# A change to a kernel

A Trainium2 kernel in raw Bass. Each change is traced through the code before it is run; then its result is given, and at the end why.

## The inputs

From the reference program:

~~~python
kernel_name = 'mk_adj_preln_d2_adj_r2_505a44'
~~~

The reference program's inputs, by name, type and shape:

~~~text
x: float32 [4096, 256]
adj: float32 [4096, 4096]
L0_gnn_weight: float32 [256, 256]
L0_gnn_bias: float32 [256]
L0_gnn_node_w: float32 [256, 1]
L0_gnn_edge_w: float32 [256, 256]
L1_gnn_W: float32 [256, 256]
~~~

## The kernel

This version passes the check below. Parts that the changes do not touch are left out, as marked.

~~~python
import math
from contextlib import ExitStack
import concourse.bass as bass
from concourse import mybir
P = 128
ALU = mybir.AluOpType
ACT = mybir.ActivationFunctionType
F32 = mybir.dt.float32
BF16 = mybir.dt.bfloat16
F16 = mybir.dt.float16
I32 = mybir.dt.int32
AX = mybir.AxisListType.X
RMAX = bass.bass_isa.ReduceOp.max
RADD = bass.bass_isa.ReduceOp.add
LN_EPS = 1e-5
EPS = 1e-10
CLIP = 1.0 - 1e-7
CLIP32 = 1.0 - 2.0 ** -23
ATCLIP = 0.5 * math.log((1.0 + CLIP32) / (1.0 - CLIP32))
NEG_BIG = -9000000000000000.0
GB = 4
SLOTS = 16
BPW = 3
TILES = 5
def gnn_program(nc, x, adj, weight, bias, node_w, edge_w, W1, out):
    N, D = x.shape
    NB = N // P
    NG = NB // GB
    assert NG % 2 == 0 and NG >= 4
    KD = D // P
    DY = D + 1
    DYP = DY + 3
    CH = 512
    NCH = N // CH
    WORK = 30240
    P0_AT = 23500
    KEY = 256
    BITS = N // KEY
    UNITS = 2
    UW = N // UNITS
    GT = GB * TILES
    EW = TILES * P
    EXP = 127 + 8
    MASK = -(1 << 23)
    TPC = CH // P
    table_h = nc.dram_tensor("table_h", [N, D], F32, kind="Internal").ap()
    table_y = nc.dram_tensor("table_y", [N, DYP], F32, kind="Internal").ap()
    rows = lambda t: t.rearrange("(b p) d -> p b d", p=P)
    x_r, out_r, th_r, ty_r = rows(x), rows(out), rows(table_h), rows(table_y)
    with ExitStack() as ctx:
        def sb(name, shape, dt=F32):
            return ctx.enter_context(nc.sbuf_tensor(name, shape, dt))
        def sem(name):
            return ctx.enter_context(nc.semaphore(name))
        bank = [ctx.enter_context(nc.psum_tensor(f"bank{i}", [P, CH], F32)) for i in range(8)]
# ... lines 56 to 61 left out
        GXW = 3 * D // 2
# ... lines 63 to 81 left out
        work = sb("work", [P, WORK])
        def arena(off, *shape, dt=F32):
            n = 1
            for s in shape:
                n *= s
            words = n if dt == F32 else (n + 1) // 2
            v = work[:, off:off + words]
            if dt != F32:
                v = v.bitcast(dt)
            if len(shape) == 2:
                v = v.rearrange("p (a b) -> p a b", a=shape[0])
            if len(shape) == 3:
                v = v.rearrange("p (a b c) -> p a b c", a=shape[0], b=shape[1])
            return v, off + words
        bar = sem("bar")
        bars = {}
        def barrier(eng):
            n = bars.get(eng, 0) + 1
            bars[eng] = n
            eng.drain().then_inc(bar, 1)
            eng.wait_ge(bar, 5 * n)
        def staged(eng, body, begun=0, rolled=True, beside=None):
            def step(n):
                stage = lambda d: (n - d, (n - d) % 2) if 0 <= n - d < NG else None
                body(stage(0), stage(1), stage(2), stage(3))
                if beside:
                    beside(n)
            if not rolled:
                for n in range(begun, NG + 3):
                    step(n)
# ... lines 112 to 118 left out
            for n in range(3 + (NG - 3) // 2 * 2, NG + 3):
                step(n)
        grp = lambda g: bass.ds(g * GB, GB) if not isinstance(g, int) else slice(g * GB, g * GB + GB)
        at = lambda b, n=1: bass.ds(b, n) if not isinstance(b, int) else slice(b, b + n)
        class Front:
            def __init__(self, t):
                self.var = sem(f"{t}_var")
                self.sqrt = sem(f"{t}_sqrt")
                self.rstd = sem(f"{t}_rstd")
                self.h = sem(f"{t}_h")
                self.t = sem(f"{t}_t")
                self.hT = sem(f"{t}_hT")
                self.prod = sem(f"{t}_prod")
                self.prod_used = sem(f"{t}_prod_used")
                self.all = [self.var, self.sqrt, self.rstd, self.h, self.t, self.hT, self.prod, self.prod_used]
# ... lines 134 to 152 left out
        def front_stats(d, f, src, g):
            for b in range(GB):
                d.bn_stats(stats[:, b, :], src[:, b, :])
            d.drain()
            for b in range(GB):
                d.bn_aggr(mv[:, b, :], stats[:, b, :])
            d.drain().then_inc(f.var, 1)
        def front_scale(d, f, g):
            d.wait_ge(f.sqrt, g + 1)
            d.reciprocal(rstd[:, :], std[:, :])
            d.drain()
            d.scalar_tensor_tensor(nmr[:, :], mv[:, :, 0], -1.0, rstd[:, :], ALU.mult, ALU.mult)
            d.drain().then_inc(f.rstd, 1)
        def front_std(a, f, g):
            a.wait_ge(f.var, g + 1)
            a.activation(std[:, :], mv[:, :, 1], ACT.Sqrt, bias=eps_t[:, 0:1])
            a.drain().then_inc(f.sqrt, 1)
        def front_norm(a, f, src, g, k):
            a.wait_ge(f.rstd, g + 1)
            a.wait_ge(f.t, GB * (g + 1))
            for b in range(GB):
                a.activation(hs[:, k, b, :], src[:, b, :], ACT.Relu, bias=nmr[:, b:b + 1],
                             scale=rstd[:, b:b + 1]).then_inc(f.h, 1)
        def front_transpose(t, f, g, k):
            t.wait_ge(f.hT, g + 1)
            for b in range(GB):
                t.wait_ge(f.h, GB * g + b + 1)
                for c in range(KD):
                    last = t.transpose(bank[b // 2][:, ((b % 2) * KD + c) * P:((b % 2) * KD + c + 1) * P],
                                       hs[:, k, b, c * P:(c + 1) * P], ident[:, :])
                last.then_inc(f.t, 1)
        def front_hT(d, f, g, k):
            d.wait_ge(f.prod, GB * (g + 1))
            for j in range(GB // 2):
                d.wait_ge(f.t, GB * (g + 2) + 2 * j + 2)
                d.tensor_copy(hT[:, k, 2 * j:2 * j + 2, :, :].rearrange("p b c n -> p (b c n)"), bank[j][:, :])
            d.drain().then_inc(f.hT, 1)
        def front_product(t, f, rhs, n, g, k):
            t.wait_ge(f.hT, g + 2)
            t.wait_ge(f.prod_used, g + 1)
            for b in range(GB):
                for c in range(KD):
                    last = t.matmul(bank[2 + b][:, 0:n], hT[:, k, b, c, :], rhs[:, c, 0:n],
                                    start=(c == 0), stop=(c == KD - 1))
                last.then_inc(f.prod, 1)
# ... lines 198 to 200 left out
        MEAN, VAR, STD, RSTD, NMR = (cs(k) for k in range(15, 20))
        BATCHES = ((0, 1, 2, 3), (4, 5, 6), (7,))
        span = lambda i: slice(BATCHES[i][0] * GB, BATCHES[i][-1] * GB + GB)
        def norm_stats(d, g):
            for b in range(GB):
                d.bn_stats(stats[:, b, :], x1[:, g * GB + b, :])
            d.drain()
            for b in range(GB):
                n = g * GB + b
                d.bn_aggr(col[:, 15:17, n:n + 1].rearrange("p a b -> p (a b)"), stats[:, b, :])
            d.drain()
        def norm_scale(d, f, i):
            d.wait_ge(f.sqrt, i + 1)
            d.reciprocal(RSTD[:, span(i)], STD[:, span(i)])
            d.drain()
            d.scalar_tensor_tensor(NMR[:, span(i)], MEAN[:, span(i)], -1.0, RSTD[:, span(i)], ALU.mult, ALU.mult)
            d.drain().then_inc(f.rstd, 1)
        def norm_root(a, f, i):
            a.wait_ge(f.var, i + 1)
            a.activation(STD[:, span(i)], VAR[:, span(i)], ACT.Sqrt, bias=eps_t[:, 0:1])
            a.drain().then_inc(f.sqrt, 1)
            a.wait_ge(f.rstd, i + 1)
        def norm_rows(a, f, g):
            for n in range(g * GB, g * GB + GB):
                a.activation(hsA[:, n, :], x1[:, n, :], ACT.Relu, bias=NMR[:, n:n + 1],
                             scale=RSTD[:, n:n + 1]).then_inc(f.h, 1)
        def norm_transposes(t, f, g):
            if g:
                t.wait_ge(f.hT, g)
            for b in range(GB):
                t.wait_ge(f.h, g * GB + b + 1)
                for c in range(KD):
                    last = t.transpose(bank[b // 2][:, ((b % 2) * KD + c) * P:((b % 2) * KD + c + 1) * P],
                                       hsA[:, g * GB + b, c * P:(c + 1) * P], ident[:, :])
                if b % 2:
                    last.then_inc(f.t, 1)
        def norm_columns(d, f, g):
            if g >= 2:
                d.wait_ge(f.prod, GB * (g - 1))
            for j in range(GB // 2):
                d.wait_ge(f.t, GB // 2 * g + j + 1)
                d.tensor_copy(hT[:, g % 2, 2 * j:2 * j + 2, :, :].rearrange("p b c n -> p (b c n)"), bank[j][:, :])
            d.drain().then_inc(f.hT, 1)
        def norm_squares(d, B, g):
            d.wait_ge(B.front.h, GB * (g + 1))
            for b in range(GB):
                n = g * GB + b
                d.tensor_tensor_reduce(out=fs[:, b, :], in0=hsA[:, n, :], in1=hsA[:, n, :], scale=1.0, scalar=0.0,
                                       op0=ALU.mult, op1=ALU.add, accum_out=S1[:, n:n + 1])
            d.drain().then_inc(B.sq1, 1)
# ... lines 251 to 284 left out
        A = {n: sem("ga_" + n) for n in (
            "hn", "staged", "stage_free", "setT", "setTc", "adj", "x", "done", "gT", "gTc", "scores",
            "masked", "max", "exp", "weights", "pt", "ptc", "agg", "aggc", "aggT", "aggTc", "proj")}
        def ga_sp(e):
            e.dma_start(hn, th_r).then_inc(A["hn"], 16)
            with e.Fori(0, NB) as i:
                e.wait_ge(A["done"], i + 1)
                e.dma_start(ad, adj[bass.ds(i * P, P), :]).then_inc(A["adj"], 16)
                e.dma_start(xr, x[bass.ds(i * P, P), :]).then_inc(A["x"], 16)
            e.wait_ge(A["done"], NB + 1)
        def ga_dve(d):
# ... lines 296 to 302 left out
            with d.Fori(0, NB) as i:
                d.wait_ge(A["adj"], 16 * (i + 1))
                d.tensor_scalar(em, ad, 0.0, NEG_BIG, ALU.is_le, ALU.mult)
                d.drain()
# ... lines 307 to 351 left out
                def add_chunk(c):
                    t.wait_ge(A["ptc"], NCH * i + c + 1)
                    for q in range(TPC):
                        n = c * TPC + q
                        last = t.matmul(bank[5][:, 0:D], pt[:, c % 2, q * P:(q + 1) * P], hn[:, n, :],
                                        start=(n == 0), stop=(n == NB - 1))
                    return last
                for c in range(NCH):
                    for q in range(TPC):
                        n = c * TPC + q
                        last = t.transpose(bank[3 + c % 2][:, q * P:(q + 1) * P], em[:, n * P:(n + 1) * P],
                                           ident[:, :])
                    last.then_inc(A["pt"], 1)
                    if c:
                        add_chunk(c - 1)
                add_chunk(NCH - 1).then_inc(A["agg"], 1)
                t.wait_ge(A["aggc"], i + 1)
                for k in range(KD):
                    last = t.transpose(bank[6][:, k * P:(k + 1) * P], ag[:, k * P:(k + 1) * P], ident[:, :])
                last.then_inc(A["aggT"], 1)
                t.wait_ge(A["aggTc"], i + 1)
                for k in range(KD):
                    last = t.matmul(bank[7][:, 0:D], agT[:, k, :], w0[:, k, :], start=(k == 0), stop=(k == KD - 1))
                last.then_inc(A["proj"], 1)
        def ga_act(a):
            a.sem_inc(A["setTc"], 1)
            with a.Fori(0, NB) as t:
                a.wait_ge(A["setT"], t + 1)
                for c in range(KD):
                    a.activation(hnT[:, c, bass.ds(t * P, P)], bank[2][:, c * P:(c + 1) * P], ACT.Copy)
                a.drain().then_inc(A["setTc"], 1)
            with a.Fori(0, NB) as i:
                a.wait_ge(A["gT"], i + 1)
                a.activation(gT.rearrange("p a b -> p (a b)"), bank[2][:, 0:D], ACT.Copy).then_inc(A["gTc"], 1)
                a.wait_ge(A["max"], i + 1)
                a.activation(em, em, ACT.Exp, bias=sc[:, 1:2], accum_out=sc[:, 2:3]).then_inc(A["exp"], 1)
                for c in range(NCH):
                    a.wait_ge(A["pt"], NCH * i + c + 1)
                    a.activation(pt[:, c % 2, :], bank[3 + c % 2][:, :], ACT.Copy).then_inc(A["ptc"], 1)
                a.wait_ge(A["agg"], i + 1)
                a.activation(ag, bank[5][:, 0:D], ACT.Copy).then_inc(A["aggc"], 1)
                a.wait_ge(A["aggT"], i + 1)
                a.activation(agT.rearrange("p a b -> p (a b)"), bank[6][:, 0:D], ACT.Copy).then_inc(A["aggTc"], 1)
        adu, o = arena(0, 2, UNITS, UW)
        abf, o = arena(o, UNITS, UW, dt=BF16)
        gat, o = arena(o, 2 * GT, D)
        gat = gat.rearrange("p (k n) d -> p k n d", k=2)
        wid, o = arena(o, BITS, P, dt=BF16)
        idb, o = arena(o, P, dt=BF16)
        iokb, o = arena(o, KEY, dt=BF16)
        upper, o = arena(o, P, dt=BF16)
        iow, o = arena(o, EW, dt=F16)
        iok, o = arena(o, KEY)
        posc, o = arena(o, TILES)
        t16, o = arena(o, 2, GB, SLOTS)
        ia, o = arena(o, GB, SLOTS)
        ib, o = arena(o, GB, SLOTS)
        wf, o = arena(o, GB, SLOTS)
        cf, o = arena(o, GB, SLOTS)
        tp, o = arena(o, GB, SLOTS)
        r1, o = arena(o, GB, SLOTS)
        e48, o = arena(o, GB, BPW * SLOTS)
        s16, o = arena(o, GB, SLOTS)
        nv, o = arena(o, 2, GB)
        nvb, o = arena(o, GB, dt=BF16)
        cnt, o = arena(o, 2, GB, UNITS)
        ends, o = arena(o, 2, GB)
        vt, o = arena(o, GB, 2 * SLOTS + 2, dt=F16)
        oh, o = arena(o, 2 * GT, SLOTS)
        oh = oh.rearrange("p (k n) s -> p k n s", k=2)
        rr, o = arena(o, GT)
        jt, o = arena(o, GT, SLOTS)
        jj, o = arena(o, GT)
        ixf, o = arena(o, 2, GT)
        ee, o = arena(o, 2, GT)
        es, o = arena(o, GB, SLOTS)
        sm, o = arena(o, 6, GB)
        pr, o = arena(o, GB, SLOTS)
        e3, o = arena(o, GT, 4, dt=BF16)
        m3, o = arena(o, GB, 4, dt=BF16)
        pe_, o = arena(o, GT)
        ot, o = arena(o, GT, P, dt=BF16)
        otp, o = arena(o, GT, P)
        am1, o = arena(o, GB, EW, dt=BF16)
        assert o <= WORK, o
        xr2 = xs
        flat = front[:, :, :].rearrange("p a n -> p (a n)")
        am = flat[:, 2 * GB * D:2 * GB * D + GB * EW].bitcast(BF16).rearrange("p (k b e) -> p k b e", k=2, b=GB)
        spare = flat[:, 2 * GB * D + GB * EW:]
        assert KEY == D
        key = fs[:, 0:2, :]
        aT = spare[:, 2 * KEY:2 * KEY + 2 * D].rearrange("p (k c n) -> p k c n", k=2, c=KD)
        low = spare[:, 2 * KEY + 2 * D:].bitcast(BF16)
        oe = low[:, 0:GT * 3 * SLOTS].rearrange("p (n q s) -> p n q s", q=3, s=SLOTS)
        zeros = low[:, GT * 3 * SLOTS:GT * 3 * SLOTS + GB * SLOTS]
# ... lines 447 to 456 left out
        L = {n: sem("fa_" + n) for n in (
            "conv",
            "pack",
            "key",
            "nv",
# ... lines 462 to 475 left out
            "pexp",
            "mx",
            "den",
            "less",
            "otp",
            "otp_act",
            "agg",
            "aggc",
            "proj",
            "x1",
            "flag1")}
        L["adj"] = [sem(f"fa_adj{n}") for n in range(2)]
        L["gat"] = [[sem(f"fa_gat{k}{b}") for b in range(GB)] for k in range(2)]
        def fast_constants(p):
            p.iota(iow, pattern=[[1, EW]], base=0, channel_multiplier=0, allow_small_or_imprecise_dtypes=True)
            p.iota(iok, pattern=[[1, KEY]], base=0, channel_multiplier=0, allow_small_or_imprecise_dtypes=True)
            p.drain()
            p.iota(posc, pattern=[[P, TILES]], base=0, channel_multiplier=1, allow_small_or_imprecise_dtypes=True)
            p.memset(wid, 0.0)
            p.tensor_copy(idb, ident[:, :])
            p.tensor_copy(iokb, iok)
            p.memset(upper, 1.0)
            p.memset(bad[:, :], 0.0)
            p.drain()
            for m in range(BITS):
                p.affine_select(out=wid[:, m, :], in_=wid[:, m, :], compare_op=ALU.not_equal, fill=float(KEY << m),
                                base=0, pattern=[[-1, P]], channel_multiplier=1)
            p.affine_select(out=upper, in_=upper, compare_op=ALU.is_gt, fill=0.0, base=0, pattern=[[1, P]],
                            channel_multiplier=-1)
            p.drain().then_inc(s_const, 1)
        def load_block(e, n, k):
            if isinstance(n, int) and n < 2:
                rows_n = adj[n * P:(n + 1) * P, :]
            else:
                e.wait_ge(L["conv"], UNITS * (n - 1))
                rows_n = adj[bass.ds(n * P, P), :]
            e.dma_start(adu[:, k, :, :].rearrange("p h n -> p (h n)"), rows_n).then_inc(L["adj"][k], 16)
        EARLY = GB + 2
        def fast_load(e):
            with e.Fori(0, (NB - EARLY) // 2) as j:
                for n in range(2):
                    load_block(e, 2 * j + EARLY + n, n)
        def unit_conv(a, g, k, u):
            b, h = u // UNITS, u % UNITS
            a.wait_ge(L["adj"][b % 2], 16 * (2 * g + b // 2 + 1))
            a.wait_ge(L["pack"], UNITS * GB * g + UNITS * b + h + 1)
            a.activation(abf[:, h, :], adu[:, b % 2, h, :], ACT.Copy,
                         accum_out=cnt[:, k, b, h:h + 1]).then_inc(L["conv"], 1)
        def early_act(a):
            def beside(n):
                if 1 <= n <= UNITS * GB:
                    unit_conv(a, 0, 0, n - 1)
                if n == NG + 2:
                    unit_conv(a, 1, 1, 0)
                    unit_conv(a, 1, 1, 1)
            return beside
        def fast_act(a):
            a.sem_inc(L["otc"], 1)
            def body(wd, ls, at_, ag_):
                def conv(u, group):
                    if group:
                        g, k = group
                        if u == 0 and not (isinstance(g, int) and g < 2):
                            a.wait_ge(L["nv"], g - 1)
                        unit_conv(a, g, k, u)
                ahead = (wd[0] + 1, 1 - wd[1]) if wd and not (isinstance(wd[0], int) and wd[0] + 1 >= NG) else None
                def ott(b):
                    if at_:
                        g, k = at_
                        if b == 0:
                            a.wait_ge(L["otp"], g + 1)
                        a.wait_ge(L["ott"], GB * g + b + 1)
                        a.activation(ot[:, b * TILES:(b + 1) * TILES, :],
                                     t6b[:, 0:EW].rearrange("p (q n) -> p q n", q=TILES),
                                     ACT.Copy).then_inc(L["otc"], 1)
                def aggregate(b):
                    if ag_:
                        g, k = ag_
                        a.wait_ge(L["agg"], GB * g + b + 2 * GB + 1)
                        a.wait_ge(L["proj"], GB * g + b + 1)
                        a.activation(aT[:, b % 2, :, :].rearrange("p c n -> p (c n)"), bank[4 + b % 2][:, 0:D],
                                     ACT.Copy).then_inc(L["aggc"], 1)
                if ls and not at_:
                    a.wait_ge(s_negmax, 1)
                    a.activation(natt[:, :], logit[:, :], ACT.Exp, bias=cs(1)[:, 1:2], accum_out=cs(0)[:, 2:3])
                    a.drain().then_inc(s_exp, 1)
                n = ag_[0] + 3 if ag_ and isinstance(ag_[0], int) else 0
                if n == NG + 2:
                    norm_root(a, bf.front, 1)
# ... lines 565 to 575 left out
                if n == NG + 2:
                    norm_rows(a, bf.front, 6)
                for u in range(2, UNITS * GB):
                    conv(u, wd)
                for b in (2, 3):
                    aggregate(b)
                if at_:
# ... lines 583 to 587 left out
                    a.drain().then_inc(L["den"], 1)
                conv(0, ahead)
                conv(1, ahead)
                if at_:
                    a.wait_ge(L["less"], g + 1)
# ... lines 593 to 595 left out
                    for n in range(BY_DVE, GT):
                        last = a.activation(otp[:, n, :], ot[:, n, :], ACT.Copy, scale=pe_[:, n:n + 1])
                    last.then_inc(L["otp_act"], 1)
            staged(a, body, 1)
# ... lines 600 to 611 left out
                                             bass.IndirectOffsetOnAxis(ix[:, k, n:n + 1], 0)) \
                            .then_inc(L["gat"][k][n // TILES], 16)
                    p.wait_ge(L["x1"], GB * g + GB)
                    p.dma_start(xr2[:, k, :, :], x_r[:, grp(g), :]).then_inc(L["x"], 16)
                    p.wait_ge(L["x"], 16 * (g + 1))
                    for b in range(GB):
                        p.tensor_tensor(xr2[:, k, b, :], xr2[:, k, b, :], bias_bc[:, :], ALU.add)
                    p.drain().then_inc(L["xb"], 1)
            staged(p, body, 1)
        ix = ixf.bitcast(I32)
        def fast_flag(p):
            p.wait_ge(L["flag1"], 1)
            p.partition_all_reduce(badc[:, 1:2], badc[:, 0:1], P, RMAX)
            p.drain()
            p.tensor_copy(flag[:, :], badc[:, 1:2])
            p.drain().then_inc(s_flag, 1)
        def general_path(eng, *parts):
            eng.wait_ge(s_flag, 1)
            f = eng.value_load(flag[0:1, 0:1], min_val=0, max_val=1)
            with eng.If(f > 0):
                for part in parts:
                    barrier(eng)
                    if part:
                        part(eng)
                eng.nop()
            with eng.Else():
                eng.nop()
        BY_DVE = GT - 10
        EB = (3, 4, 5)
        def unit_pack(t, g, u, banks):
            b, h = u // UNITS, u % UNITS
            into = bank[banks[b % 2]]
            if h == 0:
                t.wait_ge(L["key"], GB * g + b + 1)
                t.matmul(into[:, 0:KEY], idb, iokb, start=True, stop=False)
            t.wait_ge(L["conv"], UNITS * GB * g + UNITS * b + h + 1)
            for m in range(BITS // UNITS):
                mm = h * BITS // UNITS + m
                last = t.matmul(into[:, 0:KEY], wid[:, mm, :], abf[:, h, m * KEY:(m + 1) * KEY],
                                start=False, stop=(mm == BITS - 1))
            last.then_inc(L["pack"], 1)
        def early_pe(t):
            t.wait_ge(s_const, 1)
            t.sem_inc(L["pack"], UNITS)
            def beside(n):
                if 2 <= n <= UNITS * GB + 1:
                    unit_pack(t, 0, n - 2, (6, 7))
            return beside
        def fast_pe(t):
            t.sem_inc(L["agg"], 2 * GB)
            t.sem_inc(L["proj"], 2)
            def body(wd, ls, at_, ag_):
                def pack(u):
                    if wd:
                        unit_pack(t, wd[0], u, (0, 1))
                def proj(b):
                    if not ag_:
                        return
                    g, k = ag_
                    t.wait_ge(L["aggc"], GB * g + b + 1)
                    if b == 0:
                        t.wait_ge(L["x1"], GB * g + 2 * GB)
                    if b == 2 and at_:
                        t.wait_ge(L["otc"], GB * at_[0] + GB + 1)
                    for c in range(KD):
                        last = t.matmul(bank[7 - b // 2][:, b % 2 * D:(b % 2 + 1) * D], aT[:, b % 2, c, :], w0[:, c, :],
                                        start=(c == 0), stop=(c == KD - 1))
                    last.then_inc(L["proj"], 1)
                def ott(b):
                    if at_:
                        g, k = at_
                        if b == 0 and not ag_:
                            t.wait_ge(s_restfree, NG + 2)
                        if b == 0:
                            t.wait_ge(L["x1"], GB * g + GB)
                        t.wait_ge(L["otc"], GB * g + b + 1)
                        for q in range(TILES):
                            last = t.transpose(t6b[:, q * P:(q + 1) * P], am[:, k, b, q * P:(q + 1) * P], idb)
                        last.then_inc(L["ott"], 1)
# ... lines 691 to 708 left out
                if ls:
                    t.wait_ge(L["nv"], ls[0] + 1)
                    t.matmul(bank[2][:, 0:GB], upper, nvb, start=True, stop=True).then_inc(L["start"], 1)
                if ag_ and not (isinstance(ag_[0], int) and ag_[0] == 0):
                    t.wait_ge(L["aggc"], GB * ag_[0])
                for b in range(GB):
                    ott(b)
                    if b < GB - 1:
                        aggregate(b // 2, b % 2)
                if not at_:
                    pack(0)
                    pack(1)
                if ls:
                    g, k = ls
# ... lines 723 to 732 left out
                if at_:
                    pack(0)
                proj(1)
                if at_:
                    pack(1)
                if at_ and ag_:
                    t.wait_ge(L["aggc"], GB * ag_[0] + 2)
# ... lines 740 to 755 left out
                exp_g(0, GT // 4)
                pack(2)
                pack(3)
                exp_g(GT // 4, GT // 4 + 2)
                pack(4)
                pack(5)
                exp_g(GT // 4 + 2, GT // 2)
                pack(6)
                pack(7)
                if at_:
                    g, k = at_
# ... lines 767 to 781 left out
                if at_:
# ... lines 783 to 787 left out
                    last.then_inc(L["mx"], 1)
                    if isinstance(g, int) and g == NG - 1:
                        norm_transposes(t, bf.front, 0)
            staged(t, body, 1)
        def keys(d, g, k, pair, banks):
            bs = (2 * pair, 2 * pair + 1)
            d.wait_ge(L["pack"], UNITS * GB * g + UNITS * (2 * pair + 2) + UNITS)
            d.tensor_copy(ddum[:, :], eps_t[:, :])
            for b in bs:
                d.max(t16[:, k, b, 0:8], bank[banks[b % 2]][:, 0:KEY])
            d.drain()
            for b in bs:
                d.match_replace(key[:, b % 2, :], t16[:, k, b, 0:8], bank[banks[b % 2]][:, 0:KEY], -1.0) \
                    .then_inc(L["key"], 1)
            d.drain()
# ... lines 803 to 808 left out
            def beside(n):
                if n == 6:
                    keys(d, 0, 0, 0, (6, 7))
                if n == NG + 1:
                    keys(d, 0, 0, 1, (6, 7))
                if n == NG + 2:
                    d.drain()
                    d.tensor_reduce(cs(0)[:, 0:1], logit[:, :], AX, ALU.max)
                    d.drain().then_inc(s_red, 1)
                    edge_list(d, 0, 0, None)
            return beside
        def edge_list(d, g, k, at_):
# ... lines 821 to 825 left out
                if at_:
                    d.tensor_reduce(sm[:, 0, :], es, AX, ALU.max)
                then(d, d.tensor_scalar(ti, ti, KEY - 1, None, ALU.bitwise_and))
                if at_:
                    d.tensor_scalar(sm[:, 1, :], sm[:, 0, :], -1.0, None, ALU.mult)
                    d.tensor_copy(m3[:, :, 0], sm[:, 0, :])
                d.tensor_copy(cf, ti)
                if at_:
                    d.drain().then_inc(L["smax"], 1)
                    d.tensor_tensor(sm[:, 4, :], sm[:, 0, :], m3[:, :, 0], ALU.subtract)
                else:
                    d.drain()
                then(d, d.tensor_tensor(wf, t16[:, k, :, :], cf, ALU.subtract))
                if at_:
                    d.tensor_copy(m3[:, :, 1], sm[:, 4, :])
                then(d, d.tensor_scalar(tp.bitcast(I32), wf.bitcast(I32), MASK, None, ALU.bitwise_and))
                if at_:
                    d.tensor_tensor(m3[:, :, 2], sm[:, 4, :], m3[:, :, 1], ALU.subtract)
                    d.drain().then_inc(L["m3"], 1)
                for v in range(BPW):
                    if v + 1 < BPW:
                        d.tensor_tensor(r1, (wf, r1)[v > 0], tp, ALU.subtract)
                    then(d, d.tensor_tensor(e48[:, :, v * SLOTS:(v + 1) * SLOTS], tp, cf, ALU.add))
                    if v + 1 < BPW:
                        then(d, d.tensor_scalar(tp.bitcast(I32), r1.bitcast(I32), MASK, None, ALU.bitwise_and))
                for b in range(GB):
                    d.max(s16[:, b, 0:8], e48[:, b, :])
                d.drain()
                for b in range(GB):
                    d.match_replace(e48[:, b, :], s16[:, b, 0:8], e48[:, b, :], -1.0)
                d.drain()
                for b in range(GB):
                    d.max(s16[:, b, 8:16], e48[:, b, :])
                d.drain()
                d.tensor_scalar(wf, s16, float(KEY), None, ALU.is_ge)
                d.tensor_scalar(tw, s16.bitcast(I32), 23, None, ALU.logical_shift_right)
                d.tensor_reduce(alpha[:, grp(g)], cnt[:, k, :, :], AX, ALU.add)
                then(d, d.tensor_copy(ti, s16))
                d.tensor_reduce(nv[:, k, :], wf, AX, ALU.add)
                then(d, d.tensor_scalar(ti, ti, KEY - 1, None, ALU.bitwise_and))
                d.tensor_copy(nvb, nv[:, k, :])
                d.drain().then_inc(L["nv"], 1)
                d.tensor_tensor(sm[:, 5, :], alpha[:, grp(g)], nv[:, k, :], ALU.not_equal)
                d.tensor_scalar(vt[:, :, 0:SLOTS], tw, EXP, None, ALU.subtract)
                d.tensor_copy(vt[:, :, SLOTS:2 * SLOTS], ti)
                d.drain()
        def fast_dve(d):
            d.memset(zeros, 0.0)
            d.drain()
            d.sem_inc(L["otp"], 1)
            d.sem_inc(L["x1"], 2 * GB)
            bc = lambda v, shape, axis: v.unsqueeze(axis).broadcast_to(shape)
            def edges(g, k):
                d.wait_ge(L["start"], g + 1)
                then(d, d.tensor_copy(ends[:, 0, :], bank[2][:, 0:GB]))
                d.tensor_copy(vt[:, :, 2 * SLOTS:2 * SLOTS + 1].rearrange("p b o -> p (b o)"), ends[:, 0, :])
                d.tensor_copy(first_e[:, grp(g)], ends[:, 0, :])
                then(d, d.tensor_tensor(ends[:, 1, :], ends[:, 0, :], nv[:, k, :], ALU.add))
                d.tensor_copy(last_e[:, grp(g)], ends[:, 1, :])
                d.scalar_tensor_tensor(bad[:, grp(g)], ends[:, 1, :], float(EW), sm[:, 5, :], ALU.is_gt, ALU.max)
                for b in range(GB):
                    d.tensor_scalar(am1[:, b, :], iow, ends[:, 1, b:b + 1], None, ALU.is_lt)
                d.drain()
                for b in range(GB):
                    d.scalar_tensor_tensor(am[:, k, b, :], iow, ends[:, 0, b:b + 1], am1[:, b, :],
                                           ALU.is_ge, ALU.mult).then_inc(L["m"], 1)
                for v in range(2):
                    half = slice(v * GT // 2, (v + 1) * GT // 2)
                    sel = bank[2 + v][:, 0:33 * GT // 2].rearrange("p (n s) -> p n s", s=33)
                    d.wait_ge(L["v"], 2 * g + v + 1)
                    d.tensor_tensor(rr[:, half].rearrange("p (b q) -> p b q", q=TILES), bc(posc, [P, 2, TILES], 1),
                                    sel[:, :, 32].rearrange("p (b q) -> p b q", q=TILES), ALU.subtract)
                    d.tensor_copy(jt[:, half, :], sel[:, :, SLOTS:2 * SLOTS])
                d.drain()
                for v in range(2):
                    half = slice(v * GT // 2, (v + 1) * GT // 2)
                    sel = bank[2 + v][:, 0:33 * GT // 2].rearrange("p (n s) -> p n s", s=33)
                    d.scalar_tensor_tensor(jt[:, half, :], sel[:, :, 0:SLOTS], float(KEY), jt[:, half, :], ALU.mult,
                                           ALU.add)
                then(d, d.tensor_tensor(oh[:, k, :, :], bc(iok[:, 0:SLOTS], [P, GT, SLOTS], 1),
# ... lines 906 to 909 left out
                d.drain().then_inc(L["idx"], 1)
                d.tensor_copy(idx[:, bass.ds(g * GT, GT) if not isinstance(g, int) else slice(g * GT, g * GT + GT)],
                              ix[:, k, :])
            def dots(g, k, first, last):
# ... lines 914 to 926 left out
            def by_slot(g, k):
                d.drain()
                e, r = ee[:, 0, :], ee[:, 1, :]
                then(d, d.tensor_copy(e3[:, :, 0], e))
                d.tensor_tensor(pr, bc(iok[:, 0:SLOTS], [P, GB, SLOTS], 1),
                                bc(nv[:, k, :], [P, GB, SLOTS], 2), ALU.is_ge)
                then(d, d.tensor_tensor(r, e, e3[:, :, 0], ALU.subtract))
                then(d, d.tensor_copy(e3[:, :, 1], r))
                then(d, d.tensor_tensor(e3[:, :, 2], r, e3[:, :, 1], ALU.subtract))
                d.tensor_tensor(oe, bc(oh[:, k, :, :], [P, GT, 3, SLOTS], 2),
                                bc(e3[:, :, 0:3], [P, GT, 3, SLOTS], 3), ALU.mult)
                d.drain().then_inc(L["ohe"], 1)
            def row_max(g, k):
                d.wait_ge(L["es"], g + 1)
                then(d, d.scalar_tensor_tensor(es, pr, -1e30, es_sums, ALU.mult, ALU.add))
                then(d, d.tensor_reduce(sm[:, 0, :], es, AX, ALU.max))
                d.tensor_scalar(sm[:, 1, :], sm[:, 0, :], -1.0, None, ALU.mult)
                then(d, d.tensor_copy(m3[:, :, 0], sm[:, 0, :]))
                d.drain().then_inc(L["smax"], 1)
                then(d, d.tensor_tensor(sm[:, 4, :], sm[:, 0, :], m3[:, :, 0], ALU.subtract))
                then(d, d.tensor_copy(m3[:, :, 1], sm[:, 4, :]))
                d.tensor_tensor(m3[:, :, 2], sm[:, 4, :], m3[:, :, 1], ALU.subtract)
                d.drain().then_inc(L["m3"], 1)
# ... lines 950 to 963 left out
            def new_x(g, k, b):
                d.wait_ge(L["xb"], g + 1)
                d.wait_ge(L["proj"], GB * g + b // 2 * 2 + 4)
                d.scalar_tensor_tensor(x1[:, at(g * GB + b), :],
                                       bank[7 - b // 2][:, b % 2 * D:(b % 2 + 1) * D], sm[:, 3, b:b + 1],
                                       xr2[:, k, b, :], ALU.mult, ALU.add).then_inc(L["x1"], 1)
            def body(wd, ls, at_, ag_):
                if ls and not at_:
                    d.wait_ge(s_all, 1)
                    d.tensor_scalar(cs(1)[:, 1:2], cs(1)[:, 0:1], -1.0, None, ALU.mult)
                    d.drain().then_inc(s_negmax, 1)
                if ls and not at_:
                    for k in (0, 1):
                        d.wait_ge(s_th[k], 16 * NG // 2)
                if ls:
                    edges(*ls)
                if at_ and not ag_:
                    d.wait_ge(s_all, 2)
                    d.reciprocal(cs(1)[:, 3:4], cs(1)[:, 2:3])
                    d.drain()
                    d.tensor_scalar(natt[:, :], natt[:, :], cs(1)[:, 3:4], None, ALU.mult)
                n = ag_[0] + 3 if ag_ and isinstance(ag_[0], int) else 0
                if n == NG + 2:
                    norm_columns(d, bf.front, 0)
# ... lines 988 to 1040 left out
        def ask(d):
            asked[0] += 1
            d.drain().then_inc(s_asked, 1)
            d.wait_ge(s_answered, asked[0])
        def pose(d):
            asked[0] += 1
            d.drain().then_inc(s_asked, 1)
        def hear(d):
            d.wait_ge(s_answered, asked[0])
        def answer(a, o_, i_, func, then_func=None):
            answered[0] += 1
            a.wait_ge(s_asked, answered[0])
            a.activation(o_, i_, func)
            a.drain().then_inc(s_answered, 1)
            if then_func is not None:
                a.activation(tab[:, :], eps_t[:, :], then_func)
        def then(d, ins):
            d.drain()
        def root(d, i_):
            d.tensor_scalar(i_, i_, EPS * EPS, None, ALU.max)
            ask(d)
# ... lines 1062 to 1099 left out
        def lengths_act(a, part):
            if part == 0:
                answer(a, XN, S1, ACT.Sqrt, ACT.Ln)
            if part == 1:
                answer(a, ATH, T2, ACT.Ln, ACT.Sqrt)
# ... lines 1105 to 1120 left out
        def mobius_act(a):
            answer(a, MN, S2, ACT.Sqrt, ACT.Tanh)
            answer(a, TH, Z, ACT.Tanh)
# ... lines 1124 to 1128 left out
        M = {n: sem("gm_" + n) for n in ("y", "adj", "adj_used", "t", "tc", "nom", "nomc", "alpha")}
        def gm_sp(e):
            e.dma_start(yr, ty_r).then_inc(M["y"], 16)
            with e.Fori(0, NB) as i:
                e.wait_ge(M["t"], NCH * (i + 1))
                e.wait_ge(M["alpha"], i + 1)
                e.dma_start(ad2, adj[bass.ds(i * P, P), :]).then_inc(M["adj"], 16)
        def gm_pe(t):
            t.sem_inc(M["t"], NCH)
            t.wait_ge(M["y"], 16)
            with t.Fori(0, NB) as i:
                t.wait_ge(M["adj"], 16 * (i + 1))
                t.wait_ge(M["nomc"], i + 1)
                def add_chunk(c):
                    t.wait_ge(M["tc"], NCH * i + c + 1)
                    for q in range(TPC):
                        n = c * TPC + q
                        last = t.matmul(bank[5][:, 0:DY], at2[:, c % 2, q * P:(q + 1) * P], yr[:, n, 0:DY],
                                        start=(n == 0), stop=(n == NB - 1))
                    return last
# ... lines 1149 to 1157 left out
        def gm_act(a):
            a.sem_inc(M["nomc"], 1)
            with a.Fori(0, NB) as i:
                for c in range(NCH):
                    a.wait_ge(M["t"], NCH * (i + 1) + c + 1)
                    a.activation(at2[:, c % 2, :], bank[3 + c % 2][:, :], ACT.Copy).then_inc(M["tc"], 1)
                a.wait_ge(M["nom"], i + 1)
                a.activation(nom[:, bass.ds(i, 1), :], bank[5][:, 0:DY], ACT.Copy)
                a.drain().then_inc(M["nomc"], 1)
        def gm_dve(d):
            d.sem_inc(M["alpha"], 1)
            with d.Fori(0, NB) as i:
                d.wait_ge(M["adj"], 16 * (i + 1))
                d.tensor_reduce(alpha[:, bass.ds(i, 1)], ad2, AX, ALU.add).then_inc(M["alpha"], 1)
            d.wait_ge(M["nomc"], NB + 1)
            with d.Fori(0, NB) as i:
                squares(d, i)
                d.drain()
        def squares(d, n):
            v = nom[:, at(n), 0:D]
            d.scalar_tensor_tensor(fs[:, 0, :], v, 0.0, v, ALU.max, ALU.mult, accum_out=SP[:, at(n)])
            d.scalar_tensor_tensor(fs[:, 1, :], v, 0.0, v, ALU.min, ALU.mult, accum_out=SN[:, at(n)])
# ... lines 1180 to 1183 left out
        otf = otf.rearrange("p (k q) n -> p k q n", k=2)
        iow2, o = arena(o, EW, dt=F16)
        idb2, o = arena(o, P, dt=BF16)
        mm2, o = arena(o, 2, EW, dt=BF16)
        mm1, o = arena(o, EW, dt=BF16)
        se2, o = arena(o, 2, 2 * GB)
        assert o <= WORK, o
        F = {n: sem("fm_" + n) for n in (
# ... lines 1192 to 1214 left out
            def group(g, k, squared):
                d.tensor_copy(se2[:, k, 0:GB], first_e[:, grp(g)])
                d.tensor_copy(se2[:, k, GB:2 * GB], last_e[:, grp(g)])
                d.drain()
                for b in range(GB):
                    d.wait_ge(F["t"], GB * g + b + 1)
                    then(d, d.tensor_scalar(mm1, iow2, se2[:, k, GB + b:GB + b + 1], None, ALU.is_lt))
                    d.scalar_tensor_tensor(mm2[:, b % 2, :], iow2, se2[:, k, b:b + 1], mm1, ALU.is_ge, ALU.mult)
                    d.drain().then_inc(F["m"], 1)
                    if squared:
                        d.wait_ge(F["nomc"], GB * g - GB + b + 3)
                        squares(d, g * GB - GB + b)
# ... lines 1227 to 1258 left out
        def fm_act(a):
            a.sem_inc(F["tc"], 2)
            a.sem_inc(F["nomc"], 2)
            with a.Fori(0, NG // 2) as j:
                for k in (0, 1):
                    g = 2 * j + k
                    for b in range(GB):
                        a.wait_ge(F["t"], GB * g + b + 3)
                        a.wait_ge(F["nom"], GB * g + 2 * GB + b - 1)
                        a.activation(otf[:, b % 2, :, :],
                                     bank[6 + b % 2][:, :].bitcast(BF16)[:, 0:EW].rearrange("p (q n) -> p q n", q=TILES),
                                     ACT.Copy).then_inc(F["tc"], 1)
                        a.wait_ge(F["nom"], GB * g + 2 * GB + b + 1)
                        a.activation(nom[:, at(g * GB + b), :], bank[4 + b % 2][:, 0:DY], ACT.Copy)
                        a.drain().then_inc(F["nomc"], 1)
        S0, DN, RD, WW, NN, TA, FF, S5, F3, U1, U2, U3 = (cs(k) for k in range(12))
# ... lines 1275 to 1308 left out
        def midpoint_act(a):
            a.activation(tab[:, :], eps_t[:, :], ACT.Sqrt)
            a.drain()
            answer(a, col[:, 19:23, :], col[:, 14:18, :], ACT.Sqrt, ACT.Ln)
            answer(a, TA, U2, ACT.Ln, ACT.Tanh)
            answer(a, TA, NN, ACT.Tanh)
        def table_sp(e, B):
            for g in range(NG):
                e.wait_ge(B.ys[g % 2], g // 2 + 1)
                e.dma_start(ty_r[:, grp(g), :], ys[:, g, :, :]).then_inc(B.tyo, 16)
        def out_sp(e, B):
            for g in range(NG):
                e.wait_ge(B.o, GB * (g + 1))
                e.dma_start(out_r[:, grp(g), :], x1[:, grp(g), :]).then_inc(B.out, 16)
            e.wait_ge(B.out, 16 * NG)
        def table_pool(p, B):
            p.memset(ys[:, :, :, D:DYP], 0.0)
            p.drain().then_inc(B.ysz, 1)
        def second_early_act(a, B):
            for i in (0, 1):
                norm_root(a, B.front, i)
                for g in BATCHES[i]:
                    norm_rows(a, B.front, g)
        def second_act(a, B):
            f = B.front
            for g in range(NG):
                a.wait_ge(B.sq1, g + 1)
                for b in range(GB):
                    n = g * GB + b
                    a.wait_ge(f.prod, n + 1)
                    a.activation(mx[:, n, :], bank[2 + b][:, 0:D], ACT.Copy)
                    a.activation(hs[:, g % 2, b, :], bank[2 + b][:, 0:D], ACT.Square, accum_out=S2[:, n:n + 1])
                a.drain().then_inc(f.prod_used, 1)
# ... lines 1342 to 1350 left out
            for g in range(0, NG, 2):
                for b in range(GB):
                    n = g * GB + b
                    a.activation(ys[:, g, b, 0:D], mx[:, n, :], ACT.Copy, scale=GR[:, n:n + 1])
                a.activation(ys[:, g, :, D], GM1[:, g * GB:g * GB + GB], ACT.Copy)
                a.drain().then_inc(B.ys[0], 1)
        def out_act(a, B):
            midpoint_act(a)
            a.wait_ge(B.u, 1)
            for n in range(NB):
                a.activation(nom[:, n, 0:D], nom[:, n, 0:D], ACT.Relu, scale=F3[:, n:n + 1]).then_inc(B.us, 1)
        def second_pe(t, B):
            f = B.front
            def product(g):
                t.wait_ge(f.hT, g + 1)
                if g:
                    t.wait_ge(f.prod_used, g)
                for b in range(GB):
                    for c in range(KD):
                        last = t.matmul(bank[2 + b][:, 0:D], hT[:, g % 2, b, c, :], w1[:, c, :],
                                        start=(c == 0), stop=(c == KD - 1))
                    last.then_inc(f.prod, 1)
# ... lines 1373 to 1376 left out
        def second_early_dve(d, B):
            for i in (0, 1):
                for g in BATCHES[i]:
                    norm_stats(d, g)
                d.drain().then_inc(B.front.var, 1)
                norm_scale(d, B.front, i)
            for g in range(6):
                norm_squares(d, B, g)
            norm_columns(d, B.front, 0)
# ... lines 1386 to 1408 left out
        def out_dve(d, B):
            midpoint_dve(d)
            d.drain().then_inc(B.u, 1)
            for n in range(NB):
                d.wait_ge(B.us, n + 1)
                d.tensor_tensor(x1[:, n, :], nom[:, n, 0:D], x1[:, n, :], ALU.add).then_inc(B.o, 1)
        def front_pe(f, rhs, n):
            def steps(t):
                def body(st, nm, tr, pd):
                    if tr:
                        front_transpose(t, f, *tr)
                    if pd:
                        front_product(t, f, rhs, n, *pd)
                return body
            return steps
# ... lines 1424 to 1426 left out
            def load(g, k):
                e.wait_ge(f0.x_used, g + 1)
                e.dma_start(xs[:, k, :, :], x_r[:, grp(g), :]).then_inc(f0.x_in[k], 16)
# ... lines 1430 to 1438 left out
            def store(g, k):
                e.wait_ge(f0.h, GB * (g + 1))
                e.dma_start(th_r[:, grp(g), :], hs[:, k, :, :]).then_inc(s_th[k], 16)
# ... lines 1442 to 1450 left out
            def table(e):
                table_sp(e, bf)
                e.wait_ge(bf.tyo, 16 * NG)
            def back_again(e):
                for used in bf.all:
                    e.sem_clear(used)
                ga_sp(e)
# ... lines 1458 to 1467 left out
            def split(g, k):
                for b in (2, 3):
                    p.wait_ge(s_rest, GB * g + b + 1)
                    p.tensor_copy(gx_b[:, at(g * GB + b), D:2 * D], res[:, k, b, :])
                p.drain()
                for b in (2, 3, 0, 1):
                    if b == 0:
                        p.wait_ge(s_mid, g + 1)
                    blk = at(g * GB + b)
                    p.tensor_tensor(gx_b[:, blk, 2 * D:3 * D], res[:, k, b, :], gx_b[:, blk, D:2 * D],
                                    ALU.subtract)
                p.drain().then_inc(s_restfree, 1)
# ... lines 1480 to 1499 left out
        def _(a):
            a.sem_inc(f0.x_used, 2)
            a.wait_ge(s_ident, 1)
            def first(st, nm, tr, pd):
                def hi(b):
                    if pd:
                        g, k = pd
                        a.wait_ge(f0.prod, GB * (g + 2) + b + 1)
                        a.activation(gx_b[:, at(g * GB + b), 0:D], bank[2 + b][:, 0:D], ACT.Copy).then_inc(s_hi, 1)
                hi(0)
                if nm:
                    g, k = nm
                    if not isinstance(g, int) or g >= 2:
                        a.wait_ge(s_th[k], 8 * (g - k))
                    front_norm(a, f0, xs[:, k, :, :], g, k)
# ... lines 1515 to 1520 left out
                if pd:
                    g, k = pd
                    for b in (0, 1):
                        a.wait_ge(s_rest, GB * g + b + 1)
                        a.activation(gx_b[:, at(g * GB + b), D:2 * D], res[:, k, b, :], ACT.Copy)
                    a.drain().then_inc(s_mid, 1)
            staged(a, first, rolled=False, beside=early_act(a))
# ... lines 1528 to 1560 left out
        def _(d):
            d.sem_inc(f0.hT, 1)
            d.sem_inc(f0.prod_used, 1)
            def first(st, nm, tr, pd):
                def rest(b):
                    if pd:
                        g, k = pd
                        if b == 0:
                            d.wait_ge(s_restfree, g + 1)
                        d.wait_ge(s_hi, GB * g + b + 1)
                        d.tensor_tensor(res[:, k, b, :], bank[2 + b][:, 0:D], gx_b[:, at(g * GB + b), 0:D],
                                        ALU.subtract).then_inc(s_rest, 1)
                        d.tensor_copy(logit[:, at(g * GB + b)], bank[2 + b][:, D:DY])
# ... lines 1574 to 1585 left out
                if pd:
                    d.drain().then_inc(f0.prod_used, 1)
                if nm and not tr:
                    d.wait_ge(s_ewT, 1)
                    d.tensor_copy(ewT.rearrange("p a b -> p (a b)"), bank[6][:, :])
# ... lines 1591 to 1601 left out
_INS = ['x', 'adj', 'L0_gnn_weight', 'L0_gnn_bias', 'L0_gnn_node_w', 'L0_gnn_edge_w', 'L1_gnn_W']
def kernel(**inputs):
# ... lines 1604 to 1608 left out
    for name in _INS:
        a = np.ascontiguousarray(inputs[name])
        arrays[f"in_{name}"] = a
        args.append(nc.dram_tensor(f"in_{name}", a.shape, mybir.dt.from_np(a.dtype), kind="ExternalInput").ap())
    out = nc.dram_tensor("out_0", inputs['x'].shape, F32, kind="ExternalOutput").ap()
# ... lines 1614 to 1616 left out
~~~

## The check

Each version is built for the chip and then run in the instruction-level simulator with its race detector on. The run must end, and the outputs must be finite and agree with the reference within bounds. A version can fail by a data race, a semaphore race, a deadlock, NaN or inf, wrong values, a read of memory that it has not written, or a refusal by the build. The simulator fills memory that was never written with NaN and refuses most reads of bytes that still belong to an earlier tile. The race detector takes semaphore waits and drains, with what follows from them, as order. Queue order serves between TensorE's matmuls and transposes, except in the row-tile case below; on another engine it does not order a compute instruction's write after an earlier compute instruction's read, whatever the distance. It also counts as data races, when nothing orders them, two engines on one PSUM bank and 32-partition quadrant, reads included; two matmuls from different row tiles of one tiling mode into one bank and quadrant; and two Pool instructions in which different Q7 cores both read or both write the same 16 partitions, the cores being counted from each operand's start partition. A wait on an engine's compute instruction covers its earlier compute instructions. Most reads of SBUF or PSUM bytes last written under another tensor's name are refused, padding included.

## Change 1, to the kernel above

~~~diff
--- before.py
+++ after.py
@@ -393,7 +393,9 @@
                 a.wait_ge(A["aggT"], i + 1)
                 a.activation(agT.rearrange("p a b -> p (a b)"), bank[6][:, 0:D], ACT.Copy).then_inc(A["aggTc"], 1)
         adu, o = arena(0, 2, UNITS, UW)
-        abf, o = arena(o, UNITS, UW, dt=BF16)
+        upper_half = adu.rearrange("p k h n -> p (k h n)").bitcast(BF16).rearrange(
+            "p (k h n c) -> p k h n c", k=2, h=UNITS, c=2)[:, :, :, :, 1]
+        counted, o = arena(o, UNITS, UW, dt=BF16)
         gat, o = arena(o, 2 * GT, D)
         gat = gat.rearrange("p (k n) d -> p k n d", k=2)
         wid, o = arena(o, BITS, P, dt=BF16)
@@ -508,6 +510,7 @@
                 rows_n = adj[n * P:(n + 1) * P, :]
             else:
                 e.wait_ge(L["conv"], UNITS * (n - 1))
+                e.wait_ge(L["pack"], UNITS * n)
                 rows_n = adj[bass.ds(n * P, P), :]
             e.dma_start(adu[:, k, :, :].rearrange("p h n -> p (h n)"), rows_n).then_inc(L["adj"][k], 16)
         EARLY = GB + 2
@@ -518,8 +521,10 @@
         def unit_conv(a, g, k, u):
             b, h = u // UNITS, u % UNITS
             a.wait_ge(L["adj"][b % 2], 16 * (2 * g + b // 2 + 1))
-            a.wait_ge(L["pack"], UNITS * GB * g + UNITS * b + h + 1)
-            a.activation(abf[:, h, :], adu[:, b % 2, h, :], ACT.Copy,
+            before = UNITS * GB * g + u - 1
+            if not isinstance(g, int) or before > 0:
+                a.wait_ge(L["conv"], before)
+            a.activation(counted[:, h, :], adu[:, b % 2, h, :], ACT.Copy,
                          accum_out=cnt[:, k, b, h:h + 1]).then_inc(L["conv"], 1)
         def early_act(a):
             def beside(n):
@@ -644,10 +649,12 @@
             if h == 0:
                 t.wait_ge(L["key"], GB * g + b + 1)
                 t.matmul(into[:, 0:KEY], idb, iokb, start=True, stop=False)
-            t.wait_ge(L["conv"], UNITS * GB * g + UNITS * b + h + 1)
+            if h == 0:
+                t.wait_ge(L["adj"][b % 2], 16 * (2 * g + b // 2 + 1))
             for m in range(BITS // UNITS):
                 mm = h * BITS // UNITS + m
-                last = t.matmul(into[:, 0:KEY], wid[:, mm, :], abf[:, h, m * KEY:(m + 1) * KEY],
+                last = t.matmul(into[:, 0:KEY], wid[:, mm, :],
+                                upper_half[:, b % 2, h, m * KEY:(m + 1) * KEY],
                                 start=False, stop=(mm == BITS - 1))
             last.then_inc(L["pack"], 1)
         def early_pe(t):
@@ -859,6 +866,7 @@
                 d.drain()
                 d.tensor_scalar(wf, s16, float(KEY), None, ALU.is_ge)
                 d.tensor_scalar(tw, s16.bitcast(I32), 23, None, ALU.logical_shift_right)
+                d.wait_ge(L["conv"], UNITS * GB * (g + 1))
                 d.tensor_reduce(alpha[:, grp(g)], cnt[:, k, :, :], AX, ALU.add)
                 then(d, d.tensor_copy(ti, s16))
                 d.tensor_reduce(nv[:, k, :], wf, AX, ALU.add)
~~~

### Trace

1. The hunks, in order.
 - Hunk 1: `abf` becomes `counted` (same shape, bf16), and `upper_half` is a bf16 view of `adu` taking element 1 of each pair.
 - Hunk 2: `load_block` gains `e.wait_ge(L["pack"], UNITS * n)`.
 - Hunk 3: `unit_conv` loses its `pack` wait, gains a wait on its own `conv`, and writes `counted`.
 - Hunk 4: `unit_pack` loses its `conv` wait, gains an `adj` wait at `h == 0`, and streams `upper_half`.
 - Hunk 5: `edge_list` gains a `conv` wait before reading `cnt`.

2. Sizes. `BATCHES` covers groups 0 to 7, so NG = 8, NB = 32 and N = 4096. `assert KEY == D` gives D = 256, so BITS = 16 and UW = 2048. `adu` is 2·2·2048 = 8192 words. `counted` is 4096 bf16, which is 2048 words, as `abf` was. No later offset moves, so the space is unchanged.

3. Does `upper_half` name the right bytes? Flat `adu` is 8192 fp32, or 16384 bf16 after the bitcast. It splits as k=2, h=2, n=2048, c=2. Index c=1 is the high half on a little-endian word: fp32 1.0 is 0x3F800000 and its high half 0x3F80 is bf16 1.0. Zero gives zero. The path compares the summed row with a count of set bits and raises `bad` otherwise, so it is meant for 0/1 rows, and the truncation is then exact.

4. Is the operand legal? The slice `[:, b % 2, h, m*KEY:(m+1)*KEY]` is [128, 256] with a step of two elements, starting 2 bytes past a word. The Trainium skill's SBUF page asks only that an operand start at a multiple of its element size, so bf16 there is allowed. Both matmul operands are bf16 and the output is 256 columns of one bank. The bytes were written by the DMA under the same tensor `work`.

5. Does PE wait for the correct load? Block n = 4g+b uses parity b%2 and is number 2g + b//2 of that parity. Block 0 waits for 16, block 2 for 32, block 5 (g=1, b=1) for 48, and block 31 (g=7, b=3) for 16·16 = 256. The DMA page warns against two DMAs in flight on one semaphore. The load of block n waits for conv and pack of n−2, both of which waited on that semaphore, so only one is in flight. The wait at h=0 also covers the h=1 half, since one DMA brings both.

6. Can the next load overwrite what PE or ACT still reads? `pack` starts at UNITS = 2. Load 2 waits pack ≥ 4, two real packs, which is block 0. Load 6 waits pack ≥ 12, ten real packs, blocks 0 to 4. Load 31 waits pack ≥ 62, sixty real, blocks 0 to 29. The old `conv ≥ 2(n−1)` closes ACT's read the same way. The increment rides on the last matmul, so it is a completion. Both readers are covered.

7. Is the write-after-write on `counted` ordered? Unit u of group g waits conv ≥ 8g+u−1, so units up to 8g+u−2 are done, and that unit was the last to write the same h. For g=0, u=2 the wait is 1, which is unit 0. For u=0 and 1 nothing came before. At g=1, u=0 the wait is 7, which covers unit 6. For symbolic g the wait is always emitted. Nobody reads `counted`.

8. Is `cnt` safe? DVE formerly reached it through pack behind conv. Now `d.wait_ge(L["conv"], UNITS * GB * (g + 1))` is 8 for group 0 and 64 for group 7, exactly the increments of that group's end. The reuse of slot k two groups later is still held by `a.wait_ge(L["nv"], g - 1)`, and `nv` comes after the reduce and a drain.

9. Is there a deadlock in the fast phase? The old conv of block n needed the pack of block n−1, so a load needing only pack n−2 adds no stronger demand on the conv that consumes it. Pack needs `adj` and `key`; `key` for b needs packs of earlier blocks. The chain falls strictly in n. DVE's conv wait demands what `keys` formerly demanded through pack. No cycle follows.

10. Is there a deadlock in the early phase? Loads 2 to 5 now need PE packs at steps 3, 5, 7 and 9, where they needed ACT conv at steps 2, 4, 6 and 8. PE step 7 needs DVE step 6 and ACT step 6, hence the x load of group 6, whose own wait is for the norm of group 4. Store 7 is not needed by PE step 9. SP's exact early order is left out; the printed waits show no cycle.

11. Did the dropped `pack` wait carry the constants? Conv unit 0 formerly waited behind PE's `s_const`. It now writes `counted` (words 8192 to 10240) and `cnt` (16 words from 23119), both below `P0_AT` = 23500, and reads only `adu`. PE still waits `s_const` before it reads `wid`, `idb` and `iokb`.

12. Did the dropped `conv` wait order PE after something else? In the fast phase pack uses banks 0 and 1. Unit 0 of group 1 waits `key` ≥ 5, met in `keys(d, 0, 0, 1, ...)` at step 9, after the last `front_hT` copies of those banks. In steady use `key` follows the `match_replace` that read the bank. ACT reads of banks 4 and 5 have their own `aggc` waits.

13. In the early phase bank 6 is read by DVE in `d.tensor_copy(ewT..., bank[6][:, :])` at step 1, and PE writes it at step 2. What orders these besides conv? The `key` wait and the transposes' `f.h` wait remain. Where `key` gets its initial increments and where DVE's stats stand are left out, so the place stays open; no printed line shows that conv carried this order.

14. Later users of the arena: the last `counted` write is covered by DVE's conv ≥ 64, the last `adu` read by pack inside `keys`, and both precede `nv` of group 7.

15. Weighing. No certain fault was found. The riskiest new access is PE reading `adu` directly while loads recycle it, closed by `e.wait_ge(L["pack"], UNITS * n)`. The leftover doubt is the bank 6 order of step 13, a data race if conv was its only carrier. The forecast is that the version passes.

Verdict before the run: it passes the check (chance of passing: 72 in 100).

### Result

The version passed the check. It also gave the right result on a Trainium2 chip.

## Why change 1 passed

A near version failed with a data race:

~~~text
RaceCondition: Single-core race (core 0)
READ(work) without proper synchronization with prior op WRITE(work) which is Activation instruction #102, but this READ is only synchronized with Activation instructions through #101.
Prior Instruction I-1836 : ACT Activation wait:S[fa_conv]>=11 out=[dt.bfloat16@work_set+16384:[[60480, 128], [1, 2048]], dt.float32@work_set+23131:[[30240, 128], [1, 1]]] in=[dt.float32@work_set:[[30240, 128], [1, 2048]], 0, 1, 0] func=ActivationFunctionType.Copy  update:S[fa_conv]++1
[cut]
~~~

From that version to this one:

~~~diff
--- before.py
+++ after.py
@@ -867,4 +867,5 @@
                 d.tensor_scalar(wf, s16, float(KEY), None, ALU.is_ge)
                 d.tensor_scalar(tw, s16.bitcast(I32), 23, None, ALU.logical_shift_right)
+                d.wait_ge(L["conv"], UNITS * GB * (g + 1))
                 d.tensor_reduce(alpha[:, grp(g)], cnt[:, k, :, :], AX, ALU.add)
                 then(d, d.tensor_copy(ti, s16))
~~~

The row sums in `cnt` could break most easily. ACT writes them through `accum_out=cnt[:, k, b, h:h + 1]` and DVE sums them in `edge_list`. Before the change PE packed `abf` after `t.wait_ge(L["conv"], ...)`, so DVE's wait on `pack` also covered ACT. PE now streams `upper_half` after the `adj` wait, so `pack` of block 7 covers ACT only through block 5, by the `conv` wait of block 7's load. For group 1 this ends with unit 3 (the load of block 7 waits `conv` ≥ 12), and unit 4 is the first that is not covered.

The added `d.wait_ge(L["conv"], UNITS * GB * (g + 1))` restores that order: 8 for group 0, 16 for group 1, 64 for group 7, each reached by the increment of the group's last unit.

The near version lacks only this line. Its message names an ACT write whose wait, `S[fa_conv]>=11`, is 8·1 + 4 − 1: group 1, unit 4, so b = 2, h = 0. Its second output, word 23131, is `cnt[1, 2, 0]`: 12 words past the base at 23119. The message cuts off the reader. It is likely `d.tensor_reduce(alpha[:, grp(g)], cnt[:, k, :, :], AX, ALU.add)`, the only printed reader of `cnt`, which the added line directly precedes.

The rule is the check's: a read on another engine needs a semaphore wait behind the write. The chip result was right in the run given; no chip run of the near version is shown.

The trace in hindsight. Step 8 decided it: it saw that DVE had reached `cnt` "through pack behind conv" and closed the new gap with the added wait, which is the line the near version lacks. The last step called the `adu` recycling the riskiest access instead; the run points to `cnt`. The base 23119 in step 11 agrees with the message. The pass shows no race flagged on bank 6 (step 13) and no deadlock (steps 9 and 10). The right result is consistent with the high-half reading of step 3. Steps 9, 10, 12 and 13 leaned on left-out lines, such as the initial increments of `key`.

To carry over. When a consumer stops waiting on a producer because it now reads the source directly, look for side outputs of that producer, such as an accumulator, whose readers were ordered only through that consumer, and check that each gets its own wait.
